# A change to a kernel

A Trainium2 kernel in raw Bass. Each change is traced through the code before it is run; then its result is given, and at the end why.

## The inputs

From the reference program:

~~~python
kernel_name = 'mk_cond_seq_d2_seqx_r2_f8a922'
~~~

The reference program's inputs, by name, type and shape:

~~~text
x: float32 [2, 2048, 512]
cond_256: float32 [2, 128]
L0_cond_norm_w: float32 [512, 128]
L0_cond_up_w: float32 [4096, 512]
L0_cond_down_w: float32 [512, 2048]
L1_cond_Wd: float32 [128, 512]
L1_cond_bd: float32 [128]
L1_cond_Wu: float32 [512, 128]
L1_cond_bu: float32 [512]
L1_cond_Wdd: float32 [65536, 128]
L1_cond_bdd: float32 [65536]
L1_cond_Wdu: float32 [65536, 128]
L1_cond_bdu: float32 [65536]
~~~

## The kernel

This version passes the check below.

~~~python
from contextlib import ExitStack
import numpy as np
import concourse.bass as bass
from concourse import mybir
from concourse.alu_op_type import AluOpType as ALU
F32 = mybir.dt.float32
F16 = mybir.dt.float16
F8 = mybir.dt.float8e4
I32 = mybir.dt.int32
ACT = mybir.ActivationFunctionType
AX_X = mybir.AxisListType.X
AR = bass.bass_isa.ReduceOp
P = 128
B, S, D = 2, 2048, 512
FF = 2048
H = 128
BN = 128
TB = 512
WIDTHS = [TB] * (B * S // TB - 1) + [TB // 2] * 2
NB = len(WIDTHS)
FIRST = [sum(WIDTHS[:i]) for i in range(NB)]
BATCH = [t // S for t in FIRST]
LT = TB // 2
KD = D // P
NP = FF // P
UW = 2 * P
QG = 4
EPS_RMS = 1e-6
EPS_QUANT = 1e-5
DELTA_SCALE = 0.1
ROUND = 1.5 * 2.0 ** 23
EXP_MASK = 0x7F800000
RSQRT_SEED = 0x5F3759DF
NEWTON = 3
U_EXP, X_EXP = 14, 9
NG_HALF = BN * D // (4 * 512)
NG = 2 * NG_HALF
STEPS = NB * NP
DW_FIRST, DW_LAST = 4, 50
ASSEMBLE = DW_LAST + 1
def groups_of_step(p):
    n = DW_LAST - DW_FIRST + 1
    if not DW_FIRST <= p <= DW_LAST:
        return range(0)
    at = p - DW_FIRST
    return range(at * NG // n, (at + 1) * NG // n)
def adapter_step(i):
    return {0: 52, 1: 60}.get(i, (i + 2) * NP + 2)
STAT_PAIR = 10
def aux_plan():
    uses = [("scale", 0), ("stat", 0), ("rs", 0)]
    for p in range(STEPS):
        i, j = divmod(p, NP)
        uses += [("dw", g) for g in groups_of_step(p)]
        if j == STAT_PAIR and i + 1 < NB:
            uses.append(("stat", i + 1))
        for n in range(NB):
            if p == adapter_step(n):
                uses.append(("mid", n))
            if p == adapter_step(n) + 1:
                uses += [("up", n, k) for k in range(KD)]
        if j == NP - 2 and i + 1 < NB:
            uses.append(("rs", i + 1))
        if j == NP - 1:
            if i > 0:
                uses += [("y", i - 1, k) for k in range(KD)]
    uses += [("mid", NB - 2)] + [("up", NB - 2, k) for k in range(KD)]
    uses += [("y", NB - 1, k) for k in range(KD)]
    uses += [("mid", NB - 1)] + [("up", NB - 1, k) for k in range(KD)]
    return {key: n for n, key in enumerate(uses)}
def build(nc, x, cond, norm_w, up_w, down_w, Wd, bd, Wu, bu, Wdd, bdd, Wdu, bdu, out):
    aux = aux_plan()
    aux_keys = list(aux)
    with ExitStack() as ctx:
        def sb(name, shape, dt=F32):
            return ctx.enter_context(nc.sbuf_tensor(name, shape, dt))
        def sem(name):
            return ctx.enter_context(nc.semaphore(name))
        u_hi = sb("u_hi", [P, NP, KD, UW], F16)
        u_lo = sb("u_lo", [P, NP, KD, UW], F16)
        wq = sb("wq", [P, NP, D], F8)
        x_sb = sb("x_sb", [P, 4, KD, TB])
        x_hi = sb("x_hi", [P, KD, TB], F16)
        x_lo = sb("x_lo", [P, KD, TB], F16)
        h_sb = sb("h_sb", [P, NP, TB])
        q_sb = sb("q_sb", [P, NP, TB], F16)
        w_ring = sb("w_ring", [P, 4, 1024])
        gelu = sb("gelu", [P, 2, TB])
        tmp = sb("tmp", [P, 2, TB])
        work = sb("work", [P, TB])
        stage = sb("stage", [P, 2, TB])
        l1_wd = sb("l1_wd", [P, B, KD, BN])
        l1_wu = sb("l1_wu", [P, B, D])
        mid = sb("mid", [P, TB])
        hmax = sb("hmax", [P, TB])
        hmax_b = sb("hmax_b", [P, TB])
        qscale = sb("qscale", [P, TB])
        ident = sb("ident", [P, P])
        ones = sb("ones", [P, 1])
        cond_sb = sb("cond_sb", [P, 32])
        bd_sb = sb("bd_sb", [P, 1])
        bu_sb = sb("bu_sb", [P, KD])
        cs = sb("cs", [P, KD, B])
        cs_max = sb("cs_max", [P, B])
        cs_all = sb("cs_all", [P, B])
        cs_pow = sb("cs_pow", [P, B])
        cs_mul = sb("cs_mul", [P, B])
        cs_x = sb("cs_x", [P, KD, B])
        um = sb("um", [P, NP])
        um_all = sb("um_all", [P, NP])
        um_pow = sb("um_pow", [P, NP])
        um_mul = sb("um_mul", [P, NP])
        unscale = sb("unscale", [P, B, NP])
        dabs = sb("dabs", [P, 8])
        dsum = sb("dsum", [P, 1])
        dsum_all = sb("dsum_all", [P, 1])
        wmean = sb("wmean", [P, 1])
        wmul = sb("wmul", [P, 1])
        ms = sb("ms", [P, KD])
        ms_half = sb("ms_half", [P, KD])
        rs = sb("rs", [P, 2, KD])
        rs_t = sb("rs_t", [P, KD])
        u_raw = q_sb[:, :, :].rearrange("p c t -> p (c t)").bitcast(F32).rearrange(
            "p (s k m) -> p s k m", s=4, k=KD)
        d_raw = x_sb[:, 3, :, :].rearrange("p (s c) t -> p s (c t)", s=2)
        norm_raw = stage[:, 0, :]
        up_ps = [ctx.enter_context(nc.psum_tensor(f"up_ps{n}", [P, TB], F32)) for n in range(4)]
        aux_ps = [ctx.enter_context(nc.psum_tensor(f"aux_ps{n}", [P, TB], F32)) for n in range(4)]
        def bank(*key):
            return aux_ps[aux[key] % 4]
        s_small = sem("s_small")
        s_u = [sem(f"s_u{n}") for n in range(4)]
        s_d = [sem(f"s_d{n}") for n in range(2)]
        s_w = [sem(f"s_w{n}") for n in range(4)]
        s_x = [sem(f"s_load_x{n}") for n in range(4)]
        s_x0 = [sem(f"s_load_first{k}") for k in range(KD)]
        s_move = [sem(f"s_move{n}") for n in range(2)]
        s_store = [sem(f"s_store{n}") for n in range(4)]
        s_zero = sem("s_zero")
        s_const = sem("s_const")
        s_gate = sem("s_gate")
        s_val = sem("s_val")
        s_aux = sem("s_aux")
        s_um = sem("s_um")
        s_uma = sem("s_uma")
        s_umul = sem("s_umul")
        s_uhi = sem("s_uhi")
        s_ulo = sem("s_ulo")
        s_table = sem("s_table")
        s_cs = sem("s_cs")
        s_cm = sem("s_cm")
        s_cma = sem("s_cma")
        s_ms = sem("s_ms")
        s_sq = sem("s_sq")
        s_sqr = sem("s_sqr")
        s_rs = sem("s_rs")
        s_xs = sem("s_xs")
        s_xhi = sem("s_xhi")
        s_xlo = sem("s_xlo")
        s_gelu = sem("s_gelu")
        s_h = sem("s_h")
        s_gm = sem("s_gm")
        s_m = sem("s_m")
        s_ma = sem("s_ma")
        s_q = sem("s_q")
        s_x1 = sem("s_x1")
        s_relu = sem("s_relu")
        s_out = sem("s_out")
        s_dabs = sem("s_dabs")
        s_dsum = sem("s_dsum")
        s_dsuma = sem("s_dsuma")
        s_wq = sem("s_wq")
        s_stage = sem("s_stage")
        s_l1w = sem("s_l1w")
        s_chain = sem("s_chain")
        def aux_ready(eng, *key):
            eng.wait_ge(s_aux, aux[key] + 1)
        def reader_done(key):
            kind, i = key[:2]
            return {
                "scale": (s_cs, 1),
                "stat": (s_ms, i + 1),
                "rs": (s_xs, KD * (i + 1)),
                "dw": (s_stage, i + 1),
                "y": (s_x1, KD * i + key[-1] + 1),
                "mid": (s_relu, i + 1),
                "up": (s_out, KD * i + key[-1] + 1),
            }[kind]
        block = ctx.enter_context(nc.Block())
        def pieces(i, dram, k=None):
            ks = slice(0, KD) if k is None else slice(k, k + 1)
            return [(x_sb[:, i % 4, ks, t:t + LT], dram[(FIRST[i] + t) // LT][:, ks, :])
                    for t in range(0, WIDTHS[i], LT)]
        def moved(i, first=0):
            return 16 * sum(WIDTHS[n] // LT for n in range(first, i + 1) if n % 4 == i % 4)
        @block.sync
        def _(sp):
            def load_u(j):
                if j >= 4:
                    sp.wait_ge(s_ulo, j - 3)
                sp.dma_start(u_raw[:, j % 4, :, :], up_w[j]).then_inc(s_u[j % 4], 16)
            def load_d(n):
                if 2 <= n < 10:
                    sp.wait_ge(s_dabs, n - 1)
                elif n >= 10:
                    sp.wait_ge(s_wq, n - 9)
                sp.dma_start(d_raw[:, n % 2, :], down_w[n % 8]).then_inc(s_d[n % 2], 16)
            def load_w(n):
                if n >= 4:
                    sp.wait_ge(s_aux, aux["dw", (n - 4) // 2] + 1)
                src = Wdd if n < NG else Wdu
                sp.dma_start(w_ring[:, n % 4, :], src[n % NG]).then_inc(s_w[n % 4], 16)
            def load_x(i):
                if i >= 4:
                    sp.wait_ge(s_store[i % 4], moved(i - 4))
                if i == 3:
                    sp.wait_ge(s_wq, 8)
                if i == 0:
                    for k in range(KD):
                        for dst, src in pieces(i, x, k):
                            sp.dma_start(dst, src).then_inc(s_x0[k], 16)
                    return
                for dst, src in pieces(i, x):
                    sp.dma_start(dst, src).then_inc(s_x[i % 4], 16)
            def store(i):
                sp.wait_ge(s_out, KD * (i + 1))
                for src, dst in pieces(i, out):
                    sp.dma_start(dst, src).then_inc(s_store[i % 4], 16)
            load_x(0)
            sp.dma_start(norm_raw, norm_w).then_inc(s_small, 16)
            sp.wait_ge(s_zero, 1)
            sp.dma_start(cond_sb[:, 0:B], cond).then_inc(s_small, 16)
            sp.dma_start(bd_sb[:, :], bd).then_inc(s_small, 16)
            sp.dma_start(bu_sb[:, :], bu).then_inc(s_small, 16)
            load_u(0)
            load_u(1)
            load_u(2)
            for g in groups_of_step(DW_FIRST):
                load_w(2 * g)
                load_w(2 * g + 1)
            for p in range(STEPS):
                i, j = divmod(p, NP)
                if i == 0 and j + 3 < NP:
                    load_u(j + 3)
                if i == 0 and j % 2 == 0:
                    load_d(j // 2)
                if i == 1 and j < 8:
                    load_d(8 + j)
                if p >= DW_FIRST:
                    for g in groups_of_step(p + 1):
                        load_w(2 * g)
                        load_w(2 * g + 1)
                if p == DW_LAST:
                    for n, parts in ((2 * NG, (Wd, bdd)), (2 * NG + 1, (Wu, bdu))):
                        sp.wait_ge(s_aux, aux["dw", (n - 4) // 2] + 1)
                        for c, part in enumerate(parts):
                            sp.dma_start(w_ring[:, n % 4, 512 * c:512 * c + 512], part)\
                                .then_inc(s_w[n % 4], 16)
                for n in range(NB):
                    if p == adapter_step(n) + 3:
                        store(n)
                        if n == 0:
                            load_x(4)
                if j == 4 and i + 1 < NB and i + 1 != 4:
                    load_x(i + 1)
            for i in (NB - 2, NB - 1):
                store(i)
            for n in range(4):
                sp.wait_ge(s_store[n], moved(max(range(n, NB, 4))))
        @block.gpsimd
        def _(pool):
            pool.memset(ones[:, :], 1.0).then_inc(s_const, 1)
            pool.memset(ident[:, :], 1.0).then_inc(s_const, 1)
            pool.wait_ge(s_const, 2)
            pool.affine_select(out=ident[:, :], in_=ident[:, :], compare_op=ALU.is_equal, fill=0.0,
                               base=0, pattern=[[-1, P]], channel_multiplier=1).then_inc(s_const, 1)
            def all_u(j):
                pool.wait_ge(s_um, j + 1)
                pool.partition_all_reduce(um_all[:, j:j + 1], um[:, j:j + 1], P, AR.absmax)\
                    .then_inc(s_uma, 1)
            pool.wait_ge(s_cm, 1)
            pool.partition_all_reduce(cs_all[:, :], cs_max[:, :], P, AR.absmax).then_inc(s_cma, 1)
            for j in range(NP):
                all_u(j)
            pool.wait_ge(s_m, 1)
            pool.partition_all_reduce(hmax_b[:, :], hmax[:, :], P, AR.absmax).then_inc(s_ma, 1)
            pool.wait_ge(s_dsum, 1)
            pool.partition_all_reduce(dsum_all[:, :], dsum[:, :], P, AR.add).then_inc(s_dsuma, 1)
            for i in range(1, NB):
                pool.wait_ge(s_m, i + 1)
                pool.partition_all_reduce(hmax_b[:, :], hmax[:, :], P, AR.absmax).then_inc(s_ma, 1)
        @block.scalar
        def _(act):
            def squares(i):
                w = WIDTHS[i]
                if i:
                    act.wait_ge(s_x[i % 4], moved(i, 1))
                for k in range(KD):
                    if i == 0:
                        act.wait_ge(s_x0[k], moved(0))
                    n = (KD - 1) * i + k - 1
                    if k == 0:
                        if i:
                            act.wait_ge(s_gm, 2 * (i - 1) + 1)
                        dst = work[:, 0:w]
                    else:
                        if k <= 2 and i:
                            act.wait_ge(s_xlo, KD * i)
                        if k > 2:
                            act.wait_ge(s_sqr, n - 1)
                        dst = tmp[:, k % 2, 0:w]
                    act.activation(dst, x_sb[:, i % 4, k, 0:w], ACT.Square).then_inc(s_sq, 1)
            def x_high(i):
                w = WIDTHS[i]
                for k in range(KD):
                    act.wait_ge(s_xs, KD * i + k + 1)
                    act.activation(x_hi[:, k, 0:w], tmp[:, k % 2, 0:w], ACT.Copy)\
                        .then_inc(s_xhi, 1)
            def u_high(j):
                act.wait_ge(s_umul, 3 * j + 1)
                act.activation(u_hi[:, j, :, :], u_raw[:, j % 4, :, :], ACT.Copy,
                               scale=um_mul[:, j:j + 1]).then_inc(s_uhi, 1)
            def down_abs(n):
                act.wait_ge(s_d[n % 2], 16 * (n // 2 + 1))
                act.activation(d_raw[:, n % 2, :], d_raw[:, n % 2, :], ACT.Abs,
                               accum_out=dabs[:, n:n + 1]).then_inc(s_dabs, 1)
            def stage_group(g):
                aux_ready(act, "dw", g)
                if g >= 2:
                    act.wait_ge(s_move[g % 2], 16 * B * (g // 2))
                act.activation(stage[:, g % 2, :], bank("dw", g)[:, :], ACT.Copy)\
                    .then_inc(s_stage, 1)
                act.wait_ge(s_stage, g + 1)
                for b in range(B):
                    rows = stage[b:b + 97:32, g % 2, :]
                    if g < NG_HALF:
                        dst = l1_wd[g:g + 97:32, b, :, :].rearrange("q k n -> q (k n)")
                    else:
                        dst = l1_wu[g - NG_HALF:g - NG_HALF + 97:32, b, :]
                    act.dma_start(dst, rows).then_inc(s_move[g % 2], 16)
            def adapter_relu(n):
                aux_ready(act, "mid", n)
                if n:
                    aux_ready(act, "up", n - 1, KD - 1)
                w = WIDTHS[n]
                act.activation(mid[:, 0:w], bank("mid", n)[:, 0:w], ACT.Relu, bias=bd_sb[:, 0:1])\
                    .then_inc(s_relu, 1)
            act.wait_ge(s_const, 1)
            act.activation(ms_half[:, 0:1], ones[:, :], ACT.Gelu).then_inc(s_table, 1)
            squares(0)
            u_high(0)
            x_high(0)
            u_high(1)
            for p in range(STEPS):
                i, j = divmod(p, NP)
                act.wait_ge(s_gate, p + 1)
                if i == 0:
                    act.wait_ge(s_umul, 3 * (j + 1))
                if p >= 2:
                    act.wait_ge(s_h, p - 1)
                w = WIDTHS[i]
                act.activation(gelu[:, p % 2, 0:w], up_ps[2 * (p % 2)][:, 0:w], ACT.Gelu,
                               scale=unscale[:, BATCH[i], j:j + 1]).then_inc(s_gelu, 1)
                if i == 0 and j + 2 < NP:
                    u_high(j + 2)
                if i == 0 and j % 2 == 1:
                    down_abs(j // 2)
                if j > 0:
                    for g in groups_of_step(p - 1):
                        stage_group(g)
                if j == STAT_PAIR - 2 and i + 1 < NB:
                    squares(i + 1)
                for n in range(NB):
                    if p == adapter_step(n) + 1:
                        adapter_relu(n)
                if j == NP - 1 and i + 1 < NB:
                    x_high(i + 1)
                if j == NP - 1:
                    for g in groups_of_step(p):
                        stage_group(g)
            adapter_relu(NB - 2)
            adapter_relu(NB - 1)
        @block.tensor
        def _(pe):
            def take(*key):
                n = aux[key]
                if n >= 4:
                    pe.wait_ge(*reader_done(aux_keys[n - 4]))
                return aux_ps[n % 4]
            def up_half(p, half, sem_):
                i, j = divmod(p, NP)
                ps = up_ps[2 * (p % 2) + (1 - half)]
                w = WIDTHS[i]
                cols = slice(P * half, P * half + P)
                for k in range(KD):
                    if j == 0 and half == 1:
                        pe.wait_ge(s_xhi, KD * i + k + 1)
                        pe.wait_ge(s_xlo, KD * i + k + 1)
                    whi, wlo = u_hi[:, j, k, cols], u_lo[:, j, k, cols]
                    xhi, xlo = x_hi[:, k, 0:w], x_lo[:, k, 0:w]
                    pe.matmul(ps[:, 0:w], whi, xhi, start=(k == 0), stop=False)
                    pe.matmul(ps[:, 0:w], whi, xlo, start=False, stop=False)
                    mm = pe.matmul(ps[:, 0:w], wlo, xhi, start=False, stop=(k == KD - 1))
                mm.then_inc(sem_, 1)
            def pair(p):
                if p < NP:
                    pe.wait_ge(s_uhi, p + 1)
                    pe.wait_ge(s_ulo, p + 1)
                if p >= 2:
                    pe.wait_ge(s_gelu, p - 1)
                up_half(p, 1, s_gate)
                if p >= 2:
                    pe.wait_ge(s_h, p - 1)
                up_half(p, 0, s_val)
            def adapter_group(g):
                ps = take("dw", g)
                for q in range(4):
                    n = 2 * g + q // 2
                    if q % 2 == 0:
                        pe.wait_ge(s_w[n % 4], 16 * (n // 4 + 1))
                    mm = pe.matmul(ps[32 * q:32 * q + 32, :], cond_sb[:, :],
                                   w_ring[:, n % 4, 512 * (q % 2):512 * (q % 2) + 512],
                                   start=True, stop=True)
                mm.then_inc(s_aux, 1)
            def stat(i):
                ps = take("stat", i)
                pe.wait_ge(s_sqr, (KD - 1) * (i + 1))
                for t in range(WIDTHS[i] // P):
                    mm = pe.matmul(ps[:, t:t + 1], work[:, P * t:P * t + P], ones[:, :],
                                   start=True, stop=True)
                mm.then_inc(s_aux, 1)
            def spread_rs(i):
                ps = take("rs", i)
                pe.wait_ge(s_rs, i + 1)
                for t in range(WIDTHS[i] // P):
                    mm = pe.transpose(ps[:, P * t:P * t + P],
                                      rs[:, i % 2, t:t + 1].to_broadcast([P, P]), ident[:, :])
                mm.then_inc(s_aux, 1)
            def down(i, k):
                ps = take("y", i, k)
                w = WIDTHS[i]
                if k == 0:
                    pe.wait_ge(s_q, NP * (i + 1))
                    pe.wait_ge(s_wq, 8)
                for c in range(NP):
                    mm = pe.matmul(ps[:, 0:w], wq[:, c, P * k:P * k + P], q_sb[:, c, 0:w],
                                   start=(c == 0), stop=(c == NP - 1))
                mm.then_inc(s_aux, 1)
            def last_down(i):
                w = WIDTHS[i]
                banks = [take("y", i, k) for k in range(KD)]
                for c in range(NP):
                    pe.wait_ge(s_q, NP * i + c + 1)
                    for k in range(KD):
                        mm = pe.matmul(banks[k][:, 0:w], wq[:, c, P * k:P * k + P],
                                       q_sb[:, c, 0:w],
                                       start=(c == 0), stop=(c == NP - 1))
                        if c == NP - 1:
                            mm.then_inc(s_aux, 1)
            def adapter_mid(i):
                ps = take("mid", i)
                w = WIDTHS[i]
                pe.wait_ge(s_l1w, 4)
                for k in range(KD):
                    pe.wait_ge(s_x1, KD * i + k + 1)
                    mm = pe.matmul(ps[:, 0:w], l1_wd[:, BATCH[i], k, :], x_sb[:, i % 4, k, 0:w],
                                   start=(k == 0), stop=(k == KD - 1))
                mm.then_inc(s_aux, 1)
            def adapter_up(i):
                pe.wait_ge(s_relu, i + 1)
                for k in range(KD):
                    ps = take("up", i, k)
                    w = WIDTHS[i]
                    pe.matmul(ps[:, 0:w], l1_wu[:, BATCH[i], P * k:P * k + P], mid[:, 0:w],
                              start=True, stop=True).then_inc(s_aux, 1)
            pe.wait_ge(s_const, 3)
            pe.wait_ge(s_small, 64)
            ps = take("scale", 0)
            for k in range(KD):
                mm = pe.matmul(ps[:, B * k:B * k + B], norm_raw[:, P * k:P * k + P],
                               cond_sb[:, 0:B], start=True, stop=True)
            mm.then_inc(s_aux, 1)
            stat(0)
            spread_rs(0)
            for p in range(STEPS):
                i, j = divmod(p, NP)
                pair(p)
                for g in groups_of_step(p):
                    adapter_group(g)
                if j == STAT_PAIR and i + 1 < NB:
                    stat(i + 1)
                for n in range(NB):
                    if p == adapter_step(n):
                        adapter_mid(n)
                    if p == adapter_step(n) + 1:
                        adapter_up(n)
                if j == NP - 2 and i + 1 < NB:
                    spread_rs(i + 1)
                if j == NP - 1:
                    if i > 0:
                        for k in range(KD):
                            down(i - 1, k)
            adapter_mid(NB - 2)
            adapter_up(NB - 2)
            last_down(NB - 1)
            adapter_mid(NB - 1)
            adapter_up(NB - 1)
        @block.vector
        def _(dve):
            links = [0]
            def link(ins):
                ins.then_inc(s_chain, 1)
                links[0] += 1
                dve.wait_ge(s_chain, links[0])
            def power_of_two(pow_, mul, top, exp, last):
                link(dve.tensor_scalar(mul, top, 1e-30, None, ALU.max))
                link(dve.tensor_scalar(pow_.bitcast(I32), mul.bitcast(I32), EXP_MASK, None,
                                       ALU.bitwise_and))
                ins = dve.tensor_scalar(mul.bitcast(I32), pow_.bitcast(I32), -1.0,
                                        float((254 + exp) * 2 ** 23), ALU.mult, ALU.add)
                last(ins)
            def u_max(j):
                dve.wait_ge(s_u[j % 4], 16 * (j // 4 + 1))
                dve.tensor_reduce(um[:, j:j + 1],
                                  u_raw[:, j % 4, :, :].rearrange("p k m -> p (k m)"), AX_X,
                                  ALU.max, apply_absolute_value=True).then_inc(s_um, 1)
            def u_scale(j):
                dve.wait_ge(s_uma, j + 1)
                power_of_two(um_pow[:, j:j + 1], um_mul[:, j:j + 1], um_all[:, j:j + 1], U_EXP,
                             lambda ins: ins.then_inc(s_umul, 1))
                for b in range(B):
                    dve.tensor_scalar(unscale[:, b, j:j + 1], um_pow[:, j:j + 1],
                                      2.0 ** -(U_EXP + X_EXP), cs_pow[:, b:b + 1],
                                      ALU.mult, ALU.mult).then_inc(s_umul, 1)
            def u_low(j):
                dve.wait_ge(s_uhi, j + 1)
                dve.wait_ge(s_umul, 3 * j + 1)
                flat = lambda t: t.rearrange("p k m -> p (k m)")
                dve.scalar_tensor_tensor(out=flat(u_lo[:, j, :, :]),
                                         in0=flat(u_raw[:, j % 4, :, :]),
                                         scalar=um_mul[:, j:j + 1], in1=flat(u_hi[:, j, :, :]),
                                         op0=ALU.mult, op1=ALU.subtract).then_inc(s_ulo, 1)
            def condition():
                aux_ready(dve, "scale", 0)
                ins = dve.tensor_scalar(cs[:, :, :].rearrange("p k b -> p (k b)"),
                                        bank("scale", 0)[:, 0:KD * B], 1.0, None, ALU.add)
                ins.then_inc(s_cs, 1)
                dve.wait_ge(s_cs, 1)
                dve.tensor_reduce(cs_max[:, :], cs[:, :, :].rearrange("p k b -> p b k"), AX_X,
                                  ALU.max, apply_absolute_value=True).then_inc(s_cm, 1)
            def condition_scale():
                dve.wait_ge(s_cma, 1)
                power_of_two(cs_pow[:, :], cs_mul[:, :], cs_all[:, :], X_EXP, link)
                for b in range(B):
                    link(dve.tensor_scalar(cs_x[:, :, b], cs[:, :, b], cs_mul[:, b:b + 1], None,
                                           ALU.mult))
            def add_squares(i):
                for k in range(1, KD):
                    dve.wait_ge(s_sq, KD * i + k + 1)
                    n = (KD - 1) * i + k
                    if k > 1:
                        dve.wait_ge(s_sqr, n - 1)
                    w = WIDTHS[i]
                    dve.tensor_tensor(work[:, 0:w], work[:, 0:w], tmp[:, k % 2, 0:w], ALU.add)\
                        .then_inc(s_sqr, 1)
            def rsqrt(i):
                aux_ready(dve, "stat", i)
                w = WIDTHS[i] // P
                ins = dve.tensor_scalar(ms[:, 0:w], bank("stat", i)[:, 0:w], 1.0 / D, EPS_RMS,
                                        ALU.mult, ALU.add)
                ins.then_inc(s_ms, 1)
                dve.wait_ge(s_ms, i + 1)
                if i == 0:
                    dve.wait_ge(s_table, 1)
                a, half, t, y = ms[:, 0:w], ms_half[:, 0:w], rs_t[:, 0:w], rs[:, i % 2, 0:w]
                link(dve.tensor_scalar(half, a, -0.5, None, ALU.mult))
                link(dve.tensor_scalar(t.bitcast(I32), a.bitcast(I32), 1, None,
                                       ALU.logical_shift_right))
                link(dve.tensor_scalar(y.bitcast(I32), t.bitcast(I32), -1.0, float(RSQRT_SEED),
                                       ALU.mult, ALU.add))
                for n in range(NEWTON):
                    link(dve.tensor_tensor(t, y, y, ALU.mult))
                    link(dve.tensor_tensor(t, t, half, ALU.mult))
                    ins = dve.scalar_tensor_tensor(out=y, in0=t, scalar=1.5, in1=y,
                                                   op0=ALU.add, op1=ALU.mult)
                    if n < NEWTON - 1:
                        link(ins)
                ins.then_inc(s_rs, 1)
            def prepare(i, aside=None):
                w = WIDTHS[i]
                aux_ready(dve, "rs", i)
                dve.wait_ge(s_sqr, (KD - 1) * (i + 1))
                if i:
                    dve.wait_ge(s_val, NP * i)
                def low(k):
                    dve.wait_ge(s_xhi, KD * i + k + 1)
                    dve.wait_ge(s_xs, KD * i + k + 1)
                    dve.tensor_tensor(x_lo[:, k, 0:w], tmp[:, k % 2, 0:w], x_hi[:, k, 0:w],
                                      ALU.subtract).then_inc(s_xlo, 1)
                for k in range(KD):
                    if k >= 2:
                        dve.wait_ge(s_xlo, KD * i + k - 1)
                    ins = dve.scalar_tensor_tensor(
                        out=tmp[:, k % 2, 0:w], in0=bank("rs", i)[:, 0:w],
                        scalar=cs_x[:, k, BATCH[i]:BATCH[i] + 1], in1=x_sb[:, i % 4, k, 0:w],
                        op0=ALU.mult, op1=ALU.mult)
                    ins.then_inc(s_xs, 1)
                    if k >= 1:
                        low(k - 1)
                    if k == 1 and aside:
                        aside()
                low(KD - 1)
            def multiply(p):
                i, j = divmod(p, NP)
                dve.wait_ge(s_val, p + 1)
                dve.wait_ge(s_gelu, p + 1)
                if i == 0:
                    dve.wait_ge(s_umul, 3 * (j + 1))
                else:
                    dve.wait_ge(s_q, p + 1 - NP)
                w = WIDTHS[i]
                dve.scalar_tensor_tensor(out=h_sb[:, j, 0:w], in0=up_ps[2 * (p % 2) + 1][:, 0:w],
                                         scalar=unscale[:, BATCH[i], j:j + 1],
                                         in1=gelu[:, p % 2, 0:w], op0=ALU.mult, op1=ALU.mult)\
                    .then_inc(s_h, 1)
            def group_max(i, g):
                c = QG * g
                dve.wait_ge(s_h, NP * i + c + QG)
                w = WIDTHS[i]
                src = h_sb[:, c:c + QG, 0:w].rearrange("p c t -> p t c")
                if g == 0:
                    if i:
                        dve.wait_ge(s_ma, i)
                    link(dve.tensor_reduce(hmax[:, 0:w], src, AX_X, ALU.max,
                                           apply_absolute_value=True))
                    return
                if g == 1 and i > 0:
                    dve.wait_ge(s_m, i)
                if g == 1 and i > 1:
                    dve.wait_ge(s_x1, KD * (i - 1))
                if g == 2 and i + 1 < NB:
                    aux_ready(dve, "stat", i + 1)
                link(dve.tensor_reduce(work[:, 0:w], src, AX_X, ALU.max, apply_absolute_value=True))
                ins = dve.tensor_tensor(hmax[:, 0:w], hmax[:, 0:w], work[:, 0:w], ALU.max)
                if g == NP // QG - 1:
                    ins.then_inc(s_m, 1)
                else:
                    ins.then_inc(s_gm, 1)
                    dve.wait_ge(s_gm, 2 * i + g)
            def scales(i):
                dve.wait_ge(s_ma, i + 1)
                top, scale = hmax_b[:, 0:WIDTHS[i]], qscale[:, 0:WIDTHS[i]]
                link(dve.tensor_scalar(top, top, EPS_QUANT, None, ALU.max))
                link(dve.reciprocal(scale, top))
                link(dve.tensor_scalar(scale, scale, 127.0, None, ALU.mult))
            def y_scale(i):
                dve.wait_ge(s_m, min(i + 1, NB))
                if i == NB:
                    dve.wait_ge(s_x1, KD * (i - 1))
                w = WIDTHS[i - 1]
                link(dve.reciprocal(work[:, 0:w], qscale[:, 0:w]))
                link(dve.tensor_scalar(work[:, 0:w], work[:, 0:w], wmean[:, 0:1], None, ALU.mult))
            def quantise(i, c):
                if c == 0 and i:
                    aux_ready(dve, "y", i - 1, KD - 1)
                h, w = h_sb[:, c, 0:WIDTHS[i]], WIDTHS[i]
                link(dve.tensor_tensor(h, h, qscale[:, 0:w], ALU.mult))
                dve.tensor_scalar(q_sb[:, c, 0:w], h, ROUND, -ROUND, ALU.add, ALU.add)\
                    .then_inc(s_q, 1)
            def residual(i, k):
                aux_ready(dve, "y", i, k)
                w = WIDTHS[i]
                y, xk = bank("y", i, k)[:, 0:w], x_sb[:, i % 4, k, 0:w]
                link(dve.tensor_tensor(y, y, work[:, 0:w], ALU.mult))
                dve.tensor_tensor(xk, y, xk, ALU.add).then_inc(s_x1, 1)
            def finish(i, k):
                aux_ready(dve, "up", i, k)
                w = WIDTHS[i]
                xk = x_sb[:, i % 4, k, 0:w]
                dve.scalar_tensor_tensor(out=xk, in0=bank("up", i, k)[:, 0:w],
                                         scalar=bu_sb[:, k:k + 1], in1=xk,
                                         op0=ALU.add, op1=ALU.add).then_inc(s_out, 1)
            def down_mean():
                dve.wait_ge(s_dabs, 8)
                dve.tensor_reduce(dsum[:, :], dabs[:, :], AX_X, ALU.add).then_inc(s_dsum, 1)
            def down_scale():
                dve.wait_ge(s_dsuma, 1)
                link(dve.tensor_scalar(wmean[:, :], dsum_all[:, :], 1.0 / (D * FF), 1e-5,
                                       ALU.mult, ALU.max))
                link(dve.reciprocal(wmul[:, :], wmean[:, :]))
            def down_quantise(n):
                dve.wait_ge(s_d[n % 2], 16 * (4 + n // 2 + 1))
                raw = d_raw[:, n % 2, :]
                link(dve.tensor_scalar(raw, raw, wmul[:, 0:1], 1.0, ALU.mult, ALU.min))
                link(dve.tensor_scalar(raw, raw, -1.0, ROUND, ALU.max, ALU.add))
                dve.tensor_scalar(wq[:, 2 * n:2 * n + 2, :].rearrange("p c d -> p (c d)"), raw,
                                  ROUND, None, ALU.subtract, saturate=False).then_inc(s_wq, 1)
            def assemble():
                for n in range(2):
                    dve.wait_ge(s_move[n], 16 * B * NG // 2)
                for n, dst in ((0, l1_wd[:, :, :, :].rearrange("p b k n -> p b (k n)")),
                               (1, l1_wu[:, :, :])):
                    slot = (2 * NG + n) % 4
                    dve.wait_ge(s_w[slot], 16 * (NG // 2) + 32)
                    for b in range(B):
                        link(dve.tensor_tensor(dst[:, b, :], dst[:, b, :],
                                               w_ring[:, slot, 512:1024], ALU.add))
                        dve.scalar_tensor_tensor(out=dst[:, b, :], in0=dst[:, b, :],
                                                 scalar=DELTA_SCALE, in1=w_ring[:, slot, 0:512],
                                                 op0=ALU.mult, op1=ALU.add).then_inc(s_l1w, 1)
            dve.memset(cond_sb[:, :], 0.0).then_inc(s_zero, 1)
            add_squares(0)
            u_max(0)
            condition()
            rsqrt(0)
            condition_scale()
            u_scale(0)
            u_max(1)
            prepare(0, lambda: u_low(0))
            u_scale(1)
            for p in range(STEPS):
                i, j = divmod(p, NP)
                if i == 0 and j + 1 < NP:
                    u_low(j + 1)
                    if j + 2 < NP:
                        u_max(j + 2)
                if i:
                    quantise(i - 1, j)
                multiply(p)
                if i == 0 and j + 2 < NP:
                    u_scale(j + 2)
                if j == STAT_PAIR - 2 and i + 1 < NB:
                    add_squares(i + 1)
                if j == STAT_PAIR + 1 and i + 1 < NB:
                    rsqrt(i + 1)
                if j % QG == QG - 1 and j < NP - 1:
                    group_max(i, j // QG)
                if i == 1 and j < 8:
                    down_quantise(j)
                if p == ASSEMBLE:
                    assemble()
                for n in range(NB):
                    if p == adapter_step(n) + 2:
                        for k in range(KD):
                            finish(n, k)
                if j == NP - 1:
                    if i + 1 < NB:
                        prepare(i + 1)
                    group_max(i, j // QG)
                    if i == 0:
                        down_mean()
                    if i > 0:
                        y_scale(i)
                        residual(i - 1, 0)
                    scales(i)
                    if i == 0:
                        down_scale()
                    else:
                        for k in range(1, KD):
                            residual(i - 1, k)
            i = NB - 1
            for c in range(NP):
                quantise(i, c)
                if c >= 4 and c % 2 == 0 and c // 2 - 2 < KD:
                    finish(i - 1, c // 2 - 2)
            y_scale(NB)
            for k in range(KD):
                residual(i, k)
            for k in range(KD):
                finish(i, k)
def kernel(x, cond_256, L0_cond_norm_w, L0_cond_up_w, L0_cond_down_w, L1_cond_Wd, L1_cond_bd,
           L1_cond_Wu, L1_cond_bu, L1_cond_Wdd, L1_cond_bdd, L1_cond_Wdu, L1_cond_bdu):
    import concourse.bacc as bacc
    from concourse.bass_utils import run_bass_kernel_spmd
    lay = {
        "x": np.asarray(x).reshape(B * S // LT, LT, KD, P).transpose(0, 3, 2, 1),
        "cond": np.asarray(cond_256).T,
        "norm_w": np.asarray(L0_cond_norm_w).T,
        "up_w": np.asarray(L0_cond_up_w).reshape(2, NP, P, KD, P).transpose(1, 4, 3, 0, 2)
            .reshape(NP, P, KD, UW),
        "down_w": np.asarray(L0_cond_down_w).reshape(D, NP // 2, 2, P).transpose(1, 3, 2, 0)
            .reshape(NP // 2, P, 2 * D),
        "Wd": np.asarray(L1_cond_Wd).reshape(BN, KD, P).transpose(2, 1, 0).reshape(P, KD * BN),
        "bd": np.asarray(L1_cond_bd).reshape(BN, 1),
        "Wu": np.asarray(L1_cond_Wu).T,
        "bu": np.asarray(L1_cond_bu).reshape(KD, P).T,
        "Wdd": np.asarray(L1_cond_Wdd).reshape(BN, KD, 4, NG_HALF, H).transpose(3, 4, 2, 1, 0)
            .reshape(NG_HALF, H, 2, 1024).transpose(0, 2, 1, 3).reshape(NG, H, 1024),
        "bdd": np.asarray(L1_cond_bdd).reshape(BN, KD, P).transpose(2, 1, 0).reshape(P, KD * BN),
        "Wdu": np.asarray(L1_cond_Wdu).reshape(D, 4, NG_HALF, H).transpose(2, 3, 1, 0)
            .reshape(NG_HALF, H, 2, 1024).transpose(0, 2, 1, 3).reshape(NG, H, 1024),
        "bdu": np.asarray(L1_cond_bdu).reshape(D, BN).T,
    }
    nc = bacc.Bacc("TRN2", target_bir_lowering=False, num_devices=1)
    arrays, args = {}, []
    for name, a in lay.items():
        a = np.ascontiguousarray(a)
        arrays[f"in_{name}"] = a
        args.append(nc.dram_tensor(f"in_{name}", a.shape, mybir.dt.from_np(a.dtype),
                                   kind="ExternalInput").ap())
    args.append(nc.dram_tensor("out", (B * S // LT, P, KD, LT), F32, kind="ExternalOutput").ap())
    build(nc, *args)
    got = run_bass_kernel_spmd(nc, [arrays], core_ids=[0]).results[0]["out"]
    return np.ascontiguousarray(got.transpose(0, 3, 2, 1)).reshape(B, S, D)
~~~

## The check

Each version is built for the chip and then run in the instruction-level simulator with its race detector on. The run must end, and the outputs must be finite and agree with the reference within bounds. A version can fail by a data race, a semaphore race, a deadlock, NaN or inf, wrong values, a read of memory that it has not written, or a refusal by the build. The simulator fills memory that was never written with NaN and refuses most reads of bytes that still belong to an earlier tile.

## Change 1, to the kernel above

~~~diff
--- before.py
+++ after.py
@@ -36,7 +36,7 @@
 NG_HALF = BN * D // (4 * 512)
 NG = 2 * NG_HALF
 STEPS = NB * NP
-DW_FIRST, DW_LAST = 4, 50
+DW_FIRST, DW_LAST = 4, 48
 ASSEMBLE = DW_LAST + 1
 def groups_of_step(p):
     n = DW_LAST - DW_FIRST + 1
@@ -45,10 +45,12 @@
     at = p - DW_FIRST
     return range(at * NG // n, (at + 1) * NG // n)
 def adapter_step(i):
-    return {0: 52, 1: 60}.get(i, (i + 2) * NP + 2)
+    return {0: 52, 1: 58}.get(i, (i + 2) * NP + 2)
+def mid_free(n):
+    return min(adapter_step(n) // NP, NB) if n < NB - 1 else NB
 STAT_PAIR = 10
 def aux_plan():
-    uses = [("scale", 0), ("stat", 0), ("rs", 0)]
+    uses = [("stat", 0), ("scale", 0), ("rs", 0)]
     for p in range(STEPS):
         i, j = divmod(p, NP)
         uses += [("dw", g) for g in groups_of_step(p)]
@@ -93,7 +95,7 @@
         l1_wu = sb("l1_wu", [P, B, D])
         mid = sb("mid", [P, TB])
         hmax = sb("hmax", [P, TB])
-        hmax_b = sb("hmax_b", [P, TB])
+        hstep = sb("hstep", [P, TB])
         qscale = sb("qscale", [P, TB])
         ident = sb("ident", [P, P])
         ones = sb("ones", [P, 1])
@@ -162,6 +164,7 @@
         s_gm = sem("s_gm")
         s_m = sem("s_m")
         s_ma = sem("s_ma")
+        s_qm = sem("s_qm")
         s_q = sem("s_q")
         s_x1 = sem("s_x1")
         s_relu = sem("s_relu")
@@ -227,12 +230,12 @@
                 for src, dst in pieces(i, out):
                     sp.dma_start(dst, src).then_inc(s_store[i % 4], 16)
             load_x(0)
+            load_u(0)
             sp.dma_start(norm_raw, norm_w).then_inc(s_small, 16)
             sp.wait_ge(s_zero, 1)
             sp.dma_start(cond_sb[:, 0:B], cond).then_inc(s_small, 16)
             sp.dma_start(bd_sb[:, :], bd).then_inc(s_small, 16)
             sp.dma_start(bu_sb[:, :], bu).then_inc(s_small, 16)
-            load_u(0)
             load_u(1)
             load_u(2)
             for g in groups_of_step(DW_FIRST):
@@ -278,17 +281,20 @@
                 pool.wait_ge(s_um, j + 1)
                 pool.partition_all_reduce(um_all[:, j:j + 1], um[:, j:j + 1], P, AR.absmax)\
                     .then_inc(s_uma, 1)
+            def all_h(i):
+                w = WIDTHS[i]
+                pool.wait_ge(s_m, i + 1)
+                pool.partition_all_reduce(work[:, 0:w], hmax[:, 0:w], P, AR.absmax)\
+                    .then_inc(s_ma, 1)
             pool.wait_ge(s_cm, 1)
             pool.partition_all_reduce(cs_all[:, :], cs_max[:, :], P, AR.absmax).then_inc(s_cma, 1)
             for j in range(NP):
                 all_u(j)
-            pool.wait_ge(s_m, 1)
-            pool.partition_all_reduce(hmax_b[:, :], hmax[:, :], P, AR.absmax).then_inc(s_ma, 1)
+            all_h(0)
             pool.wait_ge(s_dsum, 1)
             pool.partition_all_reduce(dsum_all[:, :], dsum[:, :], P, AR.add).then_inc(s_dsuma, 1)
             for i in range(1, NB):
-                pool.wait_ge(s_m, i + 1)
-                pool.partition_all_reduce(hmax_b[:, :], hmax[:, :], P, AR.absmax).then_inc(s_ma, 1)
+                all_h(i)
         @block.scalar
         def _(act):
             def squares(i):
@@ -343,6 +349,7 @@
                 if n:
                     aux_ready(act, "up", n - 1, KD - 1)
                 w = WIDTHS[n]
+                act.wait_ge(s_x1, KD * mid_free(n))
                 act.activation(mid[:, 0:w], bank("mid", n)[:, 0:w], ACT.Relu, bias=bd_sb[:, 0:1])\
                     .then_inc(s_relu, 1)
             act.wait_ge(s_const, 1)
@@ -474,13 +481,13 @@
                     pe.matmul(ps[:, 0:w], l1_wu[:, BATCH[i], P * k:P * k + P], mid[:, 0:w],
                               start=True, stop=True).then_inc(s_aux, 1)
             pe.wait_ge(s_const, 3)
+            stat(0)
             pe.wait_ge(s_small, 64)
             ps = take("scale", 0)
             for k in range(KD):
                 mm = pe.matmul(ps[:, B * k:B * k + B], norm_raw[:, P * k:P * k + P],
                                cond_sb[:, 0:B], start=True, stop=True)
             mm.then_inc(s_aux, 1)
-            stat(0)
             spread_rs(0)
             for p in range(STEPS):
                 i, j = divmod(p, NP)
@@ -605,10 +612,10 @@
                         scalar=cs_x[:, k, BATCH[i]:BATCH[i] + 1], in1=x_sb[:, i % 4, k, 0:w],
                         op0=ALU.mult, op1=ALU.mult)
                     ins.then_inc(s_xs, 1)
+                    if k == 0 and aside:
+                        aside()
                     if k >= 1:
                         low(k - 1)
-                    if k == 1 and aside:
-                        aside()
                 low(KD - 1)
             def multiply(p):
                 i, j = divmod(p, NP)
@@ -634,10 +641,6 @@
                     link(dve.tensor_reduce(hmax[:, 0:w], src, AX_X, ALU.max,
                                            apply_absolute_value=True))
                     return
-                if g == 1 and i > 0:
-                    dve.wait_ge(s_m, i)
-                if g == 1 and i > 1:
-                    dve.wait_ge(s_x1, KD * (i - 1))
                 if g == 2 and i + 1 < NB:
                     aux_ready(dve, "stat", i + 1)
                 link(dve.tensor_reduce(work[:, 0:w], src, AX_X, ALU.max, apply_absolute_value=True))
@@ -648,30 +651,32 @@
                     ins.then_inc(s_gm, 1)
                     dve.wait_ge(s_gm, 2 * i + g)
             def scales(i):
+                w = WIDTHS[i]
                 dve.wait_ge(s_ma, i + 1)
-                top, scale = hmax_b[:, 0:WIDTHS[i]], qscale[:, 0:WIDTHS[i]]
-                link(dve.tensor_scalar(top, top, EPS_QUANT, None, ALU.max))
-                link(dve.reciprocal(scale, top))
-                link(dve.tensor_scalar(scale, scale, 127.0, None, ALU.mult))
+                link(dve.tensor_scalar(hstep[:, 0:w], work[:, 0:w], EPS_QUANT, 1.0 / 127.0,
+                                       ALU.max, ALU.mult))
+                link(dve.reciprocal(qscale[:, 0:w], hstep[:, 0:w]))
             def y_scale(i):
-                dve.wait_ge(s_m, min(i + 1, NB))
-                if i == NB:
-                    dve.wait_ge(s_x1, KD * (i - 1))
-                w = WIDTHS[i - 1]
-                link(dve.reciprocal(work[:, 0:w], qscale[:, 0:w]))
-                link(dve.tensor_scalar(work[:, 0:w], work[:, 0:w], wmean[:, 0:1], None, ALU.mult))
-            def quantise(i, c):
+                w = WIDTHS[i]
+                if i >= NB - 2:
+                    aux_ready(dve, "up", i - 1, KD - 1)
+                link(dve.tensor_scalar(mid[:, 0:w], hstep[:, 0:w], wmean[:, 0:1], None, ALU.mult))
+            def q_product(i, c):
+                w = WIDTHS[i]
+                h = h_sb[:, c, 0:w]
+                dve.tensor_tensor(h, h, qscale[:, 0:w], ALU.mult).then_inc(s_qm, 1)
+            def q_round(i, c):
+                w = WIDTHS[i]
                 if c == 0 and i:
                     aux_ready(dve, "y", i - 1, KD - 1)
-                h, w = h_sb[:, c, 0:WIDTHS[i]], WIDTHS[i]
-                link(dve.tensor_tensor(h, h, qscale[:, 0:w], ALU.mult))
-                dve.tensor_scalar(q_sb[:, c, 0:w], h, ROUND, -ROUND, ALU.add, ALU.add)\
-                    .then_inc(s_q, 1)
+                dve.wait_ge(s_qm, NP * i + c + 1)
+                dve.tensor_scalar(q_sb[:, c, 0:w], h_sb[:, c, 0:w], ROUND, -ROUND, ALU.add,
+                                  ALU.add).then_inc(s_q, 1)
             def residual(i, k):
                 aux_ready(dve, "y", i, k)
                 w = WIDTHS[i]
                 y, xk = bank("y", i, k)[:, 0:w], x_sb[:, i % 4, k, 0:w]
-                link(dve.tensor_tensor(y, y, work[:, 0:w], ALU.mult))
+                link(dve.tensor_tensor(y, y, mid[:, 0:w], ALU.mult))
                 dve.tensor_tensor(xk, y, xk, ALU.add).then_inc(s_x1, 1)
             def finish(i, k):
                 aux_ready(dve, "up", i, k)
@@ -725,7 +730,11 @@
                     if j + 2 < NP:
                         u_max(j + 2)
                 if i:
-                    quantise(i - 1, j)
+                    if j == 0:
+                        q_product(i - 1, 0)
+                    if j + 1 < NP:
+                        q_product(i - 1, j + 1)
+                    q_round(i - 1, j)
                 multiply(p)
                 if i == 0 and j + 2 < NP:
                     u_scale(j + 2)
@@ -750,7 +759,7 @@
                     if i == 0:
                         down_mean()
                     if i > 0:
-                        y_scale(i)
+                        y_scale(i - 1)
                         residual(i - 1, 0)
                     scales(i)
                     if i == 0:
@@ -759,11 +768,14 @@
                         for k in range(1, KD):
                             residual(i - 1, k)
             i = NB - 1
+            q_product(i, 0)
             for c in range(NP):
-                quantise(i, c)
-                if c >= 4 and c % 2 == 0 and c // 2 - 2 < KD:
-                    finish(i - 1, c // 2 - 2)
-            y_scale(NB)
+                if c + 1 < NP:
+                    q_product(i, c + 1)
+                q_round(i, c)
+                if 4 <= c < 4 + KD:
+                    finish(i - 1, c - 4)
+            y_scale(i)
             for k in range(KD):
                 residual(i, k)
             for k in range(KD):
~~~

### Trace

1. The hunks, in order.
- `DW_LAST` 50→48, so `ASSEMBLE` 51→49; this moves the `dw` schedule, `w_ring` loads and `assemble`.
- `adapter_step(1)` 60→58; new `mid_free(n)`.
- `aux_plan`: `stat 0` takes bank 0 and `scale 0` takes bank 1.
- `hmax_b` is removed; `hstep` [P,512] and `s_qm` are added.
- SP: `load_u(0)` is issued earlier.
- Pool: `all_h(i)` writes `work[:, 0:w]`.
- ACT: `adapter_relu` gains `act.wait_ge(s_x1, KD * mid_free(n))`.
- PE: `stat(0)` runs before `scale`.
- DVE: `aside` moves to k=0; two waits leave `group_max`; `scales` writes `hstep`; `y_scale` writes `mid`; `quantise` becomes `q_product` and `q_round`; `residual` reads `mid`; the main loop and tail are reordered.

2. Constants. 4096/512 = 8, so WIDTHS is seven 512s and two 256s: NB = 9, NP = 16, STEPS = 144, KD = 4, NG = 64. `hstep` is the same size as `hmax_b`, so space does not grow.

3. The dw schedule. There are 45 steps, with ranges at*64//45. Step 4 gets group 0. Step 48 has at = 44, which gives groups 62 and 63. SP loads these at p=47, and at p=48 waits on `aux["dw", 62]` before overwriting slots 0 and 1, which held n = 124 and 125. ACT stages 62 and 63 at p=49 after its gelu. DVE `assemble` at p=49 waits for 16*2*32 = 1024 on each `s_move`, which ACT supplies without needing DVE step 50. Does PE block on banks at p=48? Four `y(1,k)` uses come just before, and their readers are `residual(1)` at DVE p=47. That step does not depend on step 48 of PE. This closes.

4. Swapped startup. Does the plan agree with PE? PE runs `stat(0)` (s_aux=1), scale (2), then rs (3), and the plan has the same order. `stat(0)` needs `s_sqr` 3, from `add_squares(0)`, which DVE runs before `condition()`. `condition()` waits for s_aux 2; `rsqrt(0)` waits for 1. Bank 0's next user is `dw 1`, which waits `s_ms` 1. This closes.

5. `aside` at k=0. `u_low(0)` waits `s_uhi` 1. ACT does `u_high(0)` before `x_high(0)`, and its `s_umul` 1 came from `u_scale(0)`, already issued. `um_mul` and `u_raw` slot 0 are written by then. The first `s_xs` is already issued, so `x_high` can proceed. There is no cycle here.

6. `work` as Pool's output. Pool writes after `s_m` i+1, carried by the tensor_tensor that last reads `work`. `scales` reads it after `s_ma` i+1 and its `link` waits. The next DVE write is at g=1, later on the same engine. ACT `squares(i+1)` writes after `s_gm` 2i+1, which follows that. PE's `stat` read of `work` is held off by `aux_ready(dve, "stat", i + 1)` at g=2. The removed `s_x1` waits protected the old y scale in `work`; that scale now lives in `mid`. This closes.

7. `q_product`/`q_round`. At step j of i≥1, the product on chunk j+1 is issued, then `q_round` of chunk j waits `s_qm` 16(i-1)+j+1. At i=1, j=0 two products are issued and the wait is for 1; one engine raises it in issue order, and DVE is strict FIFO. `multiply` overwrites `h_sb` chunk j only after `s_q` p+1-16. The new `qscale` in `scales(i)` follows `q_round(i-1,15)`, whose `s_qm` wait covers all 16 products. `hstep` is rewritten after `y_scale(i-1)`'s linked read. This closes.

8. `mid` is now shared by `y_scale`/`residual` on DVE and by relu on ACT, with PE reading it in `adapter_up`. The guard is `act.wait_ge(s_x1, KD * mid_free(n))`. Can it be met on time? For n=0, `mid_free(0)` = min(52 // 16, 9) = 3, so ACT waits for `s_x1` ≥ 12. ACT reaches it in iteration p = 53, after gelu 53.

9. Who raises `s_x1`? Only `residual`, once per k. In the loop it runs at j == 15 with i > 0, as `residual(i - 1, k)`:
- p=31: `residual(0)`, total 4.
- p=47: `residual(1)`, total 8.
- p=63: `residual(2)`, total 12.

So 12 needs DVE to reach p = 63. DVE's `multiply(54)` has `dve.wait_ge(s_gelu, p + 1)`, i.e. 55. ACT has issued gelus 0 to 53, making 54, and gelu 54 stands after the blocked relu in ACT's program. DVE therefore stops at p=54 at the latest with `s_x1` = 8. No other engine increments it.

10. Might DVE run ahead some other way? Its stream is in program order with `residual(2)` after `multiply(54)`, so no. PE cannot help either: `adapter_up(0)` at p=53 waits `s_relu` 1, which ACT has not given. SP's `store(0)` waits `s_out` 4. The cycle is ACT relu(0) → DVE `residual(2)` → ACT gelu(54).

11. Is the count off elsewhere too? n=1: 58//16 = 3 gives 12 at p=59, while 8 are available. n=2: 66//16 = 4 gives 16 at p=67, with 12 available. Tail n=7: `mid_free` = min(146//16, 9) = 9, a wait for 36, but `residual(8)` needs `last_down(8)`, which PE issues after `adapter_up(7)`, which waits for relu(7). That is a second cycle of the same kind. Only n=8 with 36 is consistent, since all residuals precede it.

12. Anything earlier than p=53? Before it, `mid` is written by `y_scale(0)` at p=31 and `y_scale(1)` at p=47. The residual reads of `mid` are all linked on DVE before the next write. Each width is 512, so every read column was written. Operands are legal: DVE multiplies a PSUM tensor by one SBUF tensor, and Pool touches only SBUF. No data fault appears before the stall.

13. Weighing. The `s_x1` ≥ 12 wait at ACT step 53 is certain on every schedule: only 8 increments can precede it. The tail fault comes later. The forecast is that the kernel stops with ACT, DVE and PE waiting around step 53.

Verdict before the run: it deadlocks (chance of passing: 2 in 100).

### Result

The version deadlocked.

~~~text
DeadlockException: Deadlock detected!
simulate(): machine quiescent with 12 timeline(s) still parked — deadlock:
  Core 0: ACT waits for DVE, DVE waits for PE, PE waits for ACT.
  Core 0: ACT is stuck at I-1170 (Activation, kernel.py:353): s_x1 (Sem153) is 8 and must be >= 12. DVE I-7891 (TensorTensor, kernel.py:680) would add 1, but comes 86 instructions after I-7736, where DVE is stuck; 27 more instructions would add to it.
  Core 0: DVE is stuck at I-7736 (EventSemaphore, just before kernel.py:629): s_val (Sem128) is 54 and must be >= 55. PE I-3707 (Matmult, kernel.py:410) would add 1, but comes 28 instructions after I-3674, where PE is stuck; 89 more instructions would add to it.
  Core 0: PE is stuck at I-3674 (EventSemaphore, just before kernel.py:481): s_relu (Sem154) is 0 and must be >= 1. ACT I-1170 (Activation, kernel.py:353) would add 1, but ACT is stuck at it; 8 more instructions wo
~~~

## Trying a fix

Steps 8 to 11 found it: `s_x1` at 8, needing 12, is `relu(0)`'s wait; DVE's `s_val` 54 and PE's `s_relu` 0 close the cycle. `mid_free` counts the current row's residual too; subtracting one also mends the tail's 36 for n=7. The message's end is cut.

~~~diff
--- before.py
+++ after.py
@@ -48,5 +48,5 @@
     return {0: 52, 1: 58}.get(i, (i + 2) * NP + 2)
 def mid_free(n):
-    return min(adapter_step(n) // NP, NB) if n < NB - 1 else NB
+    return min(adapter_step(n) // NP, NB) - 1 if n < NB - 1 else NB
 STAT_PAIR = 10
 def aux_plan():
~~~

The waits become 8, 8, 12, 16, 20, 24, 28, 32 and 36 for n=0 to 8, each supplied by residuals that do not need that relu. They still cover every earlier DVE read of `mid`; `finish` or the `up` wait holds off the next `y_scale`. The remaining risk is a fault after step 53 that the stall hid, or altered rounding from `hstep`. Passing is likely. Chance of passing: 92 in 100.

The patched version passed the check.

The run confirms that the corrected counts remove the cycle and that nothing hidden behind it fails this check; it was not run on a chip. The patch cures the fault without excess order: for n=0 the wait covers `residual(1)`'s reads of `mid`, which ACT's `s_h` wait for 52 at step 53 already orders, while from n=1 on `adapter_mid` already waits for as many increments. These waits cover DVE's reads of `mid`; PE's reads in `adapter_up` are covered by the relu's own `aux_ready` wait on `up`. It gives up no part of the change, and no other place needs mending.

## Why change 1 failed

The rule comes from the code: a semaphore wait must be reachable by increments that do not depend on the waiting instruction or on anything placed behind it. Before the change the y scale lived in `work`, and `mid` passed only from the relu to `adapter_up`, so the relu needed no `s_x1` wait.

The same waits are in the program, so a chip would hang too (not run there).

The trace in hindsight. Steps 8 and 9 decided it and hold. The result shows the cycle closing through PE: DVE parks on `s_val`, the first wait in `multiply(54)`, ahead of the `s_gelu` wait that step 9 cites, which also could not be met. Step 10 had PE stuck on `s_relu` as reported. Step 6 is off by one row: `s_gm` 2i+1 is raised at g=1 of row i, before `scales(i)`, so the ACT write that follows `scales(i)` is that of `squares(i+2)`, which waits for 2i+3; its conclusion stands.

Step 11's tail fault was not reached by the failing run. The patched version asks for 32 there, which `residual(7)` completes at p=143.

To carry over. When a wait is added to guard a reused buffer, compute its target for each call and count the increments that the producer can issue before it needs anything placed behind that wait. Check the first call and the tail separately, since a target one block too high can make a cycle.
